# A change to a kernel

A Trainium2 kernel in Tile for eight cores. Each change is traced through the code before it is run; then its result is given, and at the end why.

## The inputs

From the reference program:

~~~python
kernel_name = 'mk_xattn_seq_d1_seqx_r4_d19f26'
~~~

The reference program's inputs, by name, type and shape, before any split over the cores:

~~~text
x: bfloat16 [32, 256, 256]
ctx_768: bfloat16 [32, 120, 192]
L0_xattn_wq1: bfloat16 [256, 1024]
L0_xattn_wk1: bfloat16 [256, 1024]
L0_xattn_wv1: bfloat16 [256, 1024]
L0_xattn_wo1: bfloat16 [1024, 256]
L0_xattn_bo1: bfloat16 [256]
L0_xattn_g1: bfloat16 [256]
L0_xattn_b1: bfloat16 [256]
L0_xattn_wq2: bfloat16 [256, 1024]
L0_xattn_wk2: bfloat16 [192, 1024]
L0_xattn_wv2: bfloat16 [192, 1024]
L0_xattn_wo2: bfloat16 [1024, 256]
L0_xattn_bo2: bfloat16 [256]
L0_xattn_g2: bfloat16 [256]
L0_xattn_b2: bfloat16 [256]
L0_xattn_w_ff1: bfloat16 [256, 2048]
L0_xattn_b_ff1: bfloat16 [2048]
L0_xattn_w_ff2: bfloat16 [1024, 256]
L0_xattn_b_ff2: bfloat16 [256]
L0_xattn_g3: bfloat16 [256]
L0_xattn_b3: bfloat16 [256]
~~~

## The kernel

This version passes the check below.

~~~python
import concourse.bass as bass
import concourse.tile as tile
from concourse import mybir
from concourse.libnrt import ArmIdentity, PhysicalAddress, get_dma_mask_from_physical, logical_to_physical_core_id
from concourse.masks import make_identity
BF = mybir.dt.bfloat16
F32 = mybir.dt.float32
I32 = mybir.dt.int32
ACT = mybir.ActivationFunctionType
ALU = mybir.AluOpType
AX = mybir.AxisListType
P = "L0_xattn_"
NB = 4
NV = 2
H = 16
SK2 = 120
EPS = 1e-5
SCALE = 64 ** -0.5
GROUPS = [list(range(8))]
PE = mybir.EngineType.PE
RLO, RHI = 2.0**-100, 2.0**100
WARM, WARM2 = 10, 1
ARMS = 512
def routes():
    table, incs = [], set()
    for k in range(ARMS):
        arm = ArmIdentity(k, n=ARMS)
        r = arm.logical % 8
        phys = logical_to_physical_core_id(arm.logical - r, arm.node_id_4, trn_type="TRN2")
        mask = get_dma_mask_from_physical(k % 128, phys)
        incs.add((r, bin(mask).count("1")))
        table.append((r, PhysicalAddress.from_phys(phys, node_id=arm.node_id_4), mask))
    assert len(incs) == 8, incs
    return table, sum(n for r, n in incs if r)
ROUTE, NSEND = routes()
ORDER = """
    L1.0// cT1/a/0 cT0/a/1 W//2 KF.2// KR.2/a/ KF.3// KR.3/a/ X1.0// pA//3 H1.0//0 KF.0// KR.0/a/ L1.1// KF.1// Q.0.0/a/2
    X1.1// Q.0.2/a/1 Q.0.3/a/3 K.0.0/a/0 Q.0.1/a/2 K.0.2/a/1 V.0.1.0/a/3 H1.1//0 K.0.1/a/2 KR.1/a/ Q.1.0/v/1 K.0.3/a/3
    L1.2// V.0.1.1/a/0 pB//2 S1.0.0// V.0.0.0/v/1 K.1.0/v/3 X1.2// Q.1.1/a/0 VF.1//21 VR.1/av/ S1.0.1// V.1.1.0/v/3
    A1.0.0//02 V.0.0.1/a/1 Q.1.3/a/3 VF.0//02 S1.0.2// L1.3// VR.0/vv/ H1.2//1 V.1.0.1/a/3 V.1.0.0/a/0 S1.0.3// K.1.2/v/2
    A1.0.1//31 K.2.0/a/0 V.1.1.1/v/2 A1.0.3//31 Q.1.2/a/0 X1.3// S1.1.0// Q.2.0/v/2 A1.0.2//30 C1.0// Q.2.3/a/1 K.2.1/a/2
    K.1.1/a/3 H1.3//1 S1.1.2// V.2.1.1/v/0 K.1.3/v/2 Q.2.1/a/3 Q.2.2/a/1 T1.0.0/va/02 S1.1.1// T1.0.1/vv/31 A1.1.0//02
    O1.0.0//3 S1.1.3// K.2.3/v/1 V.2.0.0/v/0 K.3.0/a/2 S1.2.0// A1.1.2//31 O1.0.1//0 A1.1.3//23 V.2.1.0/a/1 Q.3.0/a/0
    S1.2.1// X2.0// A1.1.1//12 C1.1// V.3.0.0/a/3 V.3.1.0/v/0 S1.3.0// T1.1.1/vv/12 A1.2.0//30 K.2.2/a/1 V.2.0.1/a/2
    H2.0//3 V.3.1.1/a/0 S1.2.2// T1.1.0/vv/12 Q.3.1/v/3 K.3.1/v/0 A1.2.1//12 S1.2.3// O1.1.0//3 K.3.2/a/0 A1.2.2//12
    A1.2.3//30 C1.2// S1.3.1// Q.3.2/v/1 A1.3.0//23 K.3.3/a/0 S1.3.2// T1.2.0/vv/12 Q.3.3/v/0 A1.3.1//31 O1.1.1//2
    S1.3.3// T1.2.1/vv/03 V.3.0.1/v/1 Q2.0.0/a/2 Q2.0.1/a/0 X2.1// A1.3.2//31 A1.3.3//20 C1.3// S2.0.0// H2.1//3 O1.2.0//1
    Q2.0.3/a/2 A2.0.0//03 O1.2.1//1 Q2.0.2/a/2 Q2.1.0/a/0 A2.0.1//31 S2.0.1// T1.3.1/vv/20 Q2.1.1/v/3 Q2.1.3/a/1 VF.2//20
    X2.2// VR.2/av/ T1.3.0/va/31 S2.1.0// H2.2//2 A2.0.3//03 O1.3.0//1 Q2.1.2/a/2 Q2.2.0/a/0 A2.0.2//31 C2.0// S2.1.1//
    A2.1.0//20 O1.3.1//3 T2.0.0/aa/12 A2.1.2//03 Q2.2.2/a/1 X2.3// Q2.2.1/a/2 Q2.2.3/a/0 A2.1.1//31 S2.2.0// A2.1.3//20
    C2.1// O2.0.0//3 T2.0.1/aa/12 T2.1.1/vv/03 S2.2.1// H2.3//1 A2.2.0//20 O2.0.1//3 Q2.3.0/a/1 Q2.3.1/a/2 A2.2.3//03
    VF.3//12 VR.3/av/ T2.1.0/va/03 S2.3.0// X3.0// A2.2.1//12 O2.1.0//0 Q2.3.2/a/3 Q2.3.3/a/1 A2.2.2//20 C2.2// O2.1.1//3
    T2.2.1/av/12 T2.2.0/av/03 S2.3.1// H3.0//1 X3.1// A2.3.0//20 O2.2.0//3 F.0.0//1 F.0.1//2 F.0.2//0 O2.2.1//3 F.0.3//1
    F.0.4//2 F.0.5//0 F.0.6//3 F.0.7//1 H3.1//2 Y.0.0//0 A2.3.2//31 F.1.0//2 F.1.1//0 X3.2// F.1.2//3 F.1.3//1 F.1.4//2
    F.1.5//0 F.1.6//3 H3.2//1 F.1.7//2 Y.0.1//0 A2.3.3//31 Y.1.0//2 A2.3.1//03 C2.3// F.2.0//1 F.2.1//2 F.2.2//0 F.2.3//3
    T2.3.0/av/12 F.2.4//0 T2.3.1/av/31 O2.3.0//2 O2.3.1//0 F.2.5//3 F.2.6//1 X3.3// F.2.7//2 Y.1.1//0 Y.2.0//3 H3.3//1
    Y.2.1//2 F.3.0//0 F.3.1//3 F.3.2//1 F.3.3//2 F.3.4//0 F.3.5//3 G.3.0.3//12 Y.3.0//0 G.3.1.3//31 Y.3.1//2
""".split()
def input_shard_spec():
    ax = ("core_a", "core_b", "hbm")
    return {"x": (ax, None, None), "ctx_768": (ax, None, None)}
def kernel(tc, ins, outs):
    nc = tc.nc
    x, ctxd, out = ins["x"], ins["ctx_768"], outs[0]
    W = {k[len(P):]: v for k, v in ins.items() if k.startswith(P)}
    import contextlib
    es = contextlib.ExitStack()
    with es:
        const = es.enter_context(tc.sbuf_pool(name="const", bufs=1))
        work = es.enter_context(tc.sbuf_pool(name="work", bufs=2))
        ps = es.enter_context(tc.psum_pool(name="ps", bufs=2))
        xs = const.tile([128, NB, 2, 256], BF, name="xs")
        rowsA = const.tile([4, 128], BF, name="rowsA")
        rowsB = const.tile([24, 128], BF, name="rowsB")
        ctx = const.tile([SK2, NB, 192], BF, name="ctx")
        wkv2_t = const.tile([128, 4096], BF, name="wkv2")
        wqk1_t = const.tile([128, 4096], BF, name="wqk1")
        def half(t, i):
            return t[:, i * 2048 : (i + 1) * 2048].rearrange("p (c n) -> p c n", c=2)
        wkv2 = {n: (wkv2_t[:, i * 1536 : i * 1536 + 1024], wkv2_t[:, i * 1536 + 1024 : i * 1536 + 1536]) for i, n in enumerate(["wk2", "wv2"])}
        wq1, wk1 = half(wqk1_t, 0), half(wqk1_t, 1)
        wvq_t = const.tile([128, 4096], BF, name="wvq")
        wv1, wq2 = half(wvq_t, 0), half(wvq_t, 1)
        v1_t = const.tile([128, NV * 2 * H * 65], BF, name="v1")
        v1_all = v1_t[:].rearrange("p (i t h d) -> p i t h d", i=NV, t=2, h=H)
        v1 = [v1_all[:, i] for i in range(NV)]
        Gs = [t[:, 0:4096].rearrange("p (r f) -> p r f", r=8) for t in (wkv2_t, wqk1_t, wvq_t, v1_t)]
        def load_x(b, e=nc.sync):
            e.dma_start(out=xs[:, b], in_=x[b].rearrange("(p t) d -> p t d", t=2))
        def load_to(dst, name, kp, e=nc.sync):
            e.dma_start(out=dst, in_=W[name][:, :].rearrange("(c p) n -> p c n", p=kp))
        def load_w(name, kp, kc, n):
            t = const.tile([kp, kc, n], BF, name=name)
            load_to(t[:], name, kp)
            return t
        def load_again():
            for n, t in (("wq1", wq1), ("wk1", wk1), ("wv1", wv1), ("wq2", wq2)):
                load_to(t, n, 128, nc.gpsimd)
            nc.vector.memset(v1_all[:, :, :, :, 64:65], 1.0)
        wz = const.tile([128, 256], BF, name="wz")
        nc.vector.memset(wz[:], 0.0)
        ident = const.tile([128, 128], BF, name="ident")
        make_identity(nc, ident[:])
        mhalf = const.tile([128, 2], F32, name="mhalf")
        nc.gpsimd.memset(mhalf[:], -0.5)
        ones = const.tile([128, 1], F32, name="ones")
        nc.gpsimd.memset(ones[:], 1.0)
        nc.sync.dma_start(out=ctx[:], in_=ctxd[:, :, :].flatten().rearrange("(p t d) -> p t d", t=NB, d=192))
        cT = const.tile([128, 2, NB * SK2], BF, name="cT")
        def load_kv2(n):
            full, rest = wkv2[n]
            nc.sync.dma_start(out=full[:, 0:512], in_=W[n][64:192, 0:512])
            nc.sync.dma_start(out=full[:, 512:1024], in_=W[n][0:128, 512:1024])
            nc.sync.dma_start(out=rest[0:64, :], in_=W[n][0:64, 0:512])
            nc.sync.dma_start(out=rest[64:128, :], in_=W[n][128:192, 512:1024])
        load_x(0, nc.scalar)
        load_kv2("wk2")
        for i, n in enumerate(["g1", "b1"]):
            nc.gpsimd.dma_start(out=rowsA[2 * i : 2 * i + 2, :], in_=W[n][:].rearrange("(c p) -> c p", p=128))
        load_to(wq1, "wq1", 128, nc.gpsimd)
        load_to(wk1, "wk1", 128, nc.gpsimd)
        load_x(1)
        load_to(wv1, "wv1", 128)
        load_kv2("wv2")
        for i, n in enumerate(["g2", "b2", "g3", "b3"]):
            nc.sync.dma_start(out=rowsB[2 * i : 2 * i + 2, :], in_=W[n][:].rearrange("(c p) -> c p", p=128))
        nc.sync.dma_start(out=rowsB[8:24, :], in_=W["b_ff1"][:].rearrange("(c p) -> c p", p=128))
        bvec = {}
        for n in ["bo1", "bo2", "b_ff2"]:
            t = const.tile([128, 256], BF, name="bc_" + n)
            nc.sync.dma_start(out=t[:], in_=W[n][:].unsqueeze(0).to_broadcast([128, 256]))
            bvec[n] = t
        load_x(2)
        load_x(3)
        wo1 = load_w("wo1", 128, 8, 256)
        load_to(wq2, "wq2", 128)
        wo2 = load_w("wo2", 128, 8, 256)
        wf1 = load_w("w_ff1", 128, 2, 2048)
        wf2 = load_w("w_ff2", 128, 8, 256)
        pcolA = const.tile([128, 4], F32, name="pcolA")
        pcolB = const.tile([128, 24], F32, name="pcolB")
        def pc(i):
            return pcolA[:, i : i + 1] if i < 4 else pcolB[:, i - 4 : i - 3]
        rall = const.tile([128, 2, NB, 8, 4], F32, name="rall")
        side = {"evac": "a", "banks": [], "ring": 3, "S": 1}
        def evac(o, i):
            if side["evac"] == "v":
                nc.vector.tensor_copy(o, i)
            else:
                nc.scalar.copy(o, i)
        def mm_tile(shape, dt, name):
            if side["banks"]:
                k = side["banks"].pop(0)
            else:
                k = side["ring"]
                side["ring"] = (k + 1) % 4
            return ps.tile(shape, dt, name=name, tag=f"mm{k}", bufs=1)
        def s_tile():
            side["S"] ^= 1
            return ps.tile([128, 2, 2, 256], F32, name="S", tag=f"S{side['S']}", bufs=1)
        v2 = const.tile([SK2, NB, H, 65], BF, name="v2")
        nc.vector.memset(v1_all[:, :, :, :, 64:65], 1.0)
        nc.vector.memset(v2[:, :, :, 64:65], 1.0)
        k2T = const.tile([128, 8, NB * SK2], BF, name="k2T")
        def u_warm(n):
            pw = mm_tile([128, 2, 256], F32, "pw")
            for k in range(n):
                nc.tensor.matmul(pw[:, k % 2, :], lhsT=wz[:, 0:128], rhs=wz[:], start=True, stop=True)
        def u_pcol(k):
            r, n = (rowsA, 4) if k == 0 else (rowsB, 24)
            pt = mm_tile([128, n], BF, "pt")
            nc.tensor.transpose(pt[:], r[:], ident[0:n, 0:n])
            nc.vector.tensor_copy(pcolA[:] if k == 0 else pcolB[:], pt[:])
        T = {}
        def ln_stats(src, key, t):
            if (key, "st") not in T:
                nb = 4 if key[0] == "h1" else 2
                T[key, "st"] = work.tile([128, 2, 6], F32, name="st", bufs=6)
                T[key, "mv"] = work.tile([128, 2, 2], F32, name="mv", bufs=6)
                T[key, "rs"] = work.tile([128, 2], F32, name="rs", bufs=6)
                T[key, "xn"] = work.tile([128, 2, 256], BF, name="xn" + key[0], bufs=nb)
            st, mv = T[key, "st"], T[key, "mv"]
            nc.vector.bn_stats(st[:, t, :], src[:, t, :])
            nc.vector.bn_aggr(mv[:, t, :], st[:, t, :])
        def ln_rstd(key):
            mv, rs = T[key, "mv"], T[key, "rs"]
            nc.gpsimd.tensor_scalar(rs[:], mv[:, :, 1], EPS, None, ALU.add)
            nc.gpsimd.tensor_tensor(rs[:], rs[:], mhalf[:], ALU.pow)
        def u_xn(src, key, bias=None):
            mv, rs, xn = T[key, "mv"], T[key, "rs"], T[key, "xn"]
            for t in range(2):
                nc.vector.tensor_scalar(xn[:, t, :], src[:, t, :], mv[:, t, 0:1], rs[:, t : t + 1], ALU.subtract, ALU.mult)
            if bias:
                nc.gpsimd.tensor_tensor(src[:], src[:], bvec[bias][:].unsqueeze(1).to_broadcast([128, 2, 256]), ALU.add)
        def u_hT(key, gi):
            xn = T[key, "xn"]
            tr = mm_tile([128, 2, 256], BF, "trh")
            for c in range(2):
                for t in range(2):
                    nc.tensor.transpose(tr[:, c, t * 128 : (t + 1) * 128], xn[:, t, c * 128 : (c + 1) * 128], ident[:])
            hT = work.tile([128, 2, 256], BF, name="hT", bufs=6)
            for c in range(2):
                nc.vector.tensor_scalar(
                    hT[:, c, :], tr[:, c, :], pc(4 * gi + c), pc(4 * gi + 2 + c), ALU.mult, ALU.add
                )
            T[key, "hT"] = hT
        def u_projT(w, hkey, okey, m2):
            hT = T[hkey, "hT"]
            if okey not in T:
                T[okey] = work.tile([128, 8, 256], BF, name=okey[0], bufs=2)
            o = T[okey]
            pm = mm_tile([128, 2, 256], F32, "pm")
            for mi in range(2):
                m = m2 * 2 + mi
                for c in range(2):
                    nc.tensor.matmul(pm[:, mi, :], lhsT=w[:, c, m * 128 : (m + 1) * 128], rhs=hT[:, c, :], start=c == 0, stop=c == 1)
            evac(o[:, m2 * 2 : m2 * 2 + 2, :], pm[:])
        def u_v1(b, t, hf):
            hT = T[("h1", b), "hT"]
            pm = mm_tile([128, 512], F32, "pv")
            for c in range(2):
                nc.tensor.matmul(pm[:], lhsT=hT[:, c, t * 128 : (t + 1) * 128], rhs=wv1[:, c, hf * 512 : (hf + 1) * 512], start=c == 0, stop=c == 1)
            evac(v1[b % NV][:, t, hf * 8 : hf * 8 + 8, 0:64], pm[:].rearrange("p (h d) -> p h d", d=64))
        def u_cT(c):
            tr = mm_tile([128, NB, SK2], BF, "trc")
            for t in range(NB):
                nc.tensor.transpose(tr[:, t, :], ctx[:, t, c * 64 : c * 64 + 128], ident[0:SK2, 0:SK2])
            evac(cT[:, c, :].rearrange("p (b t s) -> p t b s", b=NB, t=NB), tr[:].rearrange("p t (b s) -> p t b s", b=NB))
        def kv2_full(key, shapes, ops, w):
            if key[0] == "pk2":
                S = s_tile()
                T["S", *key] = S[:].rearrange("p i k n -> p i (k n)")[:, :, 0 : NB * SK2]
                T[key] = [T["S", *key][:, i] for i in range(2)]
            else:
                T[key] = [mm_tile(shapes, F32, key[0]) for _ in range(2)]
            for i, pm in enumerate(T[key]):
                lhsT, rhs = ops(w[0], cT[:, 1 - i, :], i * 512)
                nc.tensor.matmul(pm[:], lhsT=lhsT, rhs=rhs, start=True, stop=False)
        def kv2_rest(key, ops, w):
            for i, pm in enumerate(T[key]):
                rows = slice(i * 64, i * 64 + 64)
                lhsT, rhs = ops(w[1][rows], cT[rows, i, :], 0)
                nc.tensor.matmul(pm[:], lhsT=lhsT, rhs=rhs, start=False, stop=True)
            return T[key]
        def k2_ops(m):
            return lambda w, c, at: (w[:, at + m * 128 : at + (m + 1) * 128], c)
        def v2_ops(b):
            return lambda w, c, at: (c[:, b * SK2 : (b + 1) * SK2], w[:, at : at + 512])
        def u_k2f(m):
            kv2_full(("pk2", m), [128, NB * SK2], k2_ops(m), wkv2["wk2"])
        def u_k2r(m):
            kv2_rest(("pk2", m), k2_ops(m), wkv2["wk2"])
            evac(k2T[:].rearrange("p (i m) n -> p i m n", i=2)[:, :, m, :], T["S", "pk2", m])
        def u_v2f(b):
            kv2_full(("pv2", b), [SK2, 512], v2_ops(b), wkv2["wv2"])
        def u_v2r(b):
            engs = side["evac"]
            for hf, pm in enumerate(kv2_rest(("pv2", b), v2_ops(b), wkv2["wv2"])):
                side["evac"] = engs[hf % len(engs)]
                evac(v2[:, b, hf * 8 : hf * 8 + 8, 0:64], pm[:].rearrange("p (h d) -> p h d", d=64))
        def norm_pairs(Os, Osb, ai, b, j0):
            for k, O in enumerate(Os):
                nc.vector.reciprocal(rall[:, ai, b, j0 + k, :], O[:, :, 64])
            for k, O in enumerate(Os):
                j = j0 + k
                nc.vector.tensor_tensor(
                    Osb[:, :, j * 128 : (j + 1) * 128].rearrange("p t (h d) -> p h t d", h=2),
                    O[:, :, 0:64].rearrange("p (h t) d -> p h t d", h=2),
                    rall[:, ai, b, j, :].rearrange("p (h t) -> p h t", h=2).unsqueeze(3).to_broadcast([128, 2, 2, 64]),
                    ALU.mult,
                )
        def add_bias(src, n, key):
            t = work.tile([128, 2, 256], F32, name=key[0], bufs=2)
            nc.gpsimd.tensor_tensor(t[:], src, bvec[n][:].unsqueeze(1).to_broadcast([128, 2, 256]), ALU.add)
            T[key] = t
        def u_OT(okey, t):
            Osb = T[okey]
            trs = [mm_tile([128, 8, 64], BF, "tro") for _ in range(2)]
            for m in range(8):
                for r, tr in enumerate(trs):
                    rows = slice(r * 64, r * 64 + 64)
                    nc.tensor.transpose(tr[:, m, :], Osb[rows, t, m * 128 : (m + 1) * 128], ident[rows, rows])
            OT = work.tile([128, 8, 128], BF, name="OT", bufs=4)
            T[okey, "OT", t] = OT
            engs = side["evac"]
            for r, tr in enumerate(trs):
                side["evac"] = engs[r % len(engs)]
                evac(OT[:, :, r * 64 : r * 64 + 64], tr[:])
        def u_oproj(okey, wo, reskey, xkey, lnkey, t):
            OT = T[okey, "OT", t]
            if xkey not in T:
                T[xkey] = work.tile([128, 2, 256], F32, name=xkey[0], bufs=4)
            pm = mm_tile([128, 256], F32, "po")
            for m in range(8):
                nc.tensor.matmul(pm[:], lhsT=OT[:, m, :], rhs=wo[:, m, :], start=m == 0, stop=m == 7)
            xo = T[xkey]
            nc.vector.tensor_tensor(xo[:, t, :], pm[:], T[reskey][:, t, :], ALU.add)
            ln_stats(xo, lnkey, t)
            if t == 1:
                ln_rstd(lnkey)
        def S1(b, j):
            kT, qT = T["kT", b], T["qT", b]
            S = s_tile()
            for kt in range(2):
                for h in range(2):
                    hp = slice(h * 64, h * 64 + 64)
                    nc.tensor.matmul(S[:, h, kt, :], lhsT=kT[hp, j, kt * 128 : (kt + 1) * 128], rhs=qT[hp, j, :], start=True, stop=True)
            PT = work.tile([128, 2, 2, 256], BF, name="PT", bufs=8)
            nc.scalar.activation(PT[:], S[:], ACT.Exp, scale=SCALE)
            return PT
        def exact_rows(S, ncol, n):
            mx = work.tile([128, 2], F32, name="mx", bufs=2)
            nc.vector.tensor_reduce(mx[:, 0:ncol], S, AX.X, ALU.max)
            nc.vector.tensor_scalar(mx[:, 0:ncol], mx[:, 0:ncol], -SCALE, None, ALU.mult)
            Pq = work.tile([128, 2, 256], BF, name="Pq", bufs=2)
            for i in range(ncol):
                nc.scalar.activation(Pq[:, i, 0:n], S[:, i, :], ACT.Exp, bias=mx[:, i : i + 1], scale=SCALE)
            return Pq
        def S1_exact(b, j):
            kT, qT = T["kT", b], T["qT", b]
            PT = work.tile([128, 2, 2, 256], BF, name="PT", bufs=8)
            for h in range(2):
                hp = slice(h * 64, h * 64 + 64)
                S = s_tile()
                for qt in range(2):
                    nc.tensor.matmul(S[:, 0, qt, :], lhsT=qT[hp, j, qt * 128 : (qt + 1) * 128], rhs=kT[hp, j, :], start=True, stop=True)
                Pq = exact_rows(S[:, 0], 2, 256)
                tr = mm_tile([128, 2, 256], BF, "trp")
                for qt in range(2):
                    for kt in range(2):
                        nc.tensor.transpose(tr[:, kt, qt * 128 : (qt + 1) * 128], Pq[:, qt, kt * 128 : (kt + 1) * 128], ident[:])
                nc.vector.tensor_copy(PT[:, h], tr[:])
            return PT
        def S2_exact(b, j2):
            qT = T["q2T", b]
            PT = work.tile([128, 2, 2, 256], BF, name="PT", bufs=8)
            for jj in range(2):
                j = j2 * 2 + jj
                for h in range(2):
                    hp = slice(h * 64, h * 64 + 64)
                    S = s_tile()
                    for qt in range(2):
                        nc.tensor.matmul(
                            S[:, 0, qt, 0:SK2],
                            lhsT=qT[hp, j, qt * 128 : (qt + 1) * 128],
                            rhs=k2T[hp, j, b * SK2 : (b + 1) * SK2],
                            start=True,
                            stop=True,
                        )
                    Pq = exact_rows(S[:, 0, :, 0:SK2], 2, SK2)
                    tr = mm_tile([128, 2, 256], BF, "trp")
                    for qt in range(2):
                        nc.tensor.transpose(tr[0:SK2, 0, qt * 128 : (qt + 1) * 128], Pq[:, qt, 0:SK2], ident[:])
                    nc.vector.tensor_copy(PT[0:SK2, h, jj, :], tr[0:SK2, 0, :])
            return PT
        def AV1(b, j, PT):
            if ("O1", b) not in T:
                T["O1", b] = work.tile([128, 2, 1024], BF, name="Osb", bufs=4)
            v = v1[b % NV]
            O = mm_tile([128, 4, 65], F32, "O")
            for h in range(2):
                for qt in range(2):
                    for kt in range(2):
                        nc.tensor.matmul(
                            O[:, h * 2 + qt, :], lhsT=PT[:, h, kt, qt * 128 : (qt + 1) * 128], rhs=v[:, kt, 2 * j + h, :], start=kt == 0, stop=kt == 1
                        )
            return O
        def S2(b, j2):
            qT = T["q2T", b]
            S = s_tile()
            for jj in range(2):
                j = j2 * 2 + jj
                for h in range(2):
                    hp = slice(h * 64, h * 64 + 64)
                    nc.tensor.matmul(S[0:SK2, h, jj, :], lhsT=k2T[hp, j, b * SK2 : (b + 1) * SK2], rhs=qT[hp, j, :], start=True, stop=True)
            PT = work.tile([128, 2, 2, 256], BF, name="PT", bufs=8)
            nc.scalar.activation(PT[0:SK2], S[0:SK2], ACT.Exp, scale=SCALE)
            return PT
        def AV2(b, j, PT):
            if ("O2", b) not in T:
                T["O2", b] = work.tile([128, 2, 1024], BF, name="Osb", bufs=4)
            O = mm_tile([128, 4, 65], F32, "O")
            for h in range(2):
                for qt in range(2):
                    nc.tensor.matmul(
                        O[:, h * 2 + qt, :], lhsT=PT[0:SK2, h, j % 2, qt * 128 : (qt + 1) * 128], rhs=v2[:, b, 2 * j + h, :], start=True, stop=True
                    )
            return O
        def u_ff1(b, m):
            hT = T[("h3", b), "hT"]
            if ("at", b) not in T:
                T["at", b] = work.tile([128, 8, 256], BF, name="at", bufs=2)
            at = T["at", b]
            pm = mm_tile([128, 2, 256], F32, "pf")
            for gi in (1, 0):
                for c in range(2):
                    nc.tensor.matmul(
                        pm[:, gi, :], lhsT=wf1[:, c, gi * 1024 + m * 128 : gi * 1024 + (m + 1) * 128], rhs=hT[:, c, :], start=c == 0, stop=c == 1
                    )
            ge = work.tile([128, 256], BF, name="ge", bufs=3)
            nc.scalar.activation(ge[:], pm[:, 1, :], ACT.Gelu, bias=pc(20 + m))
            nc.vector.scalar_tensor_tensor(at[:, m, :], pm[:, 0, :], pc(12 + m), ge[:], ALU.add, ALU.mult)
        def u_ff1_half(b, t, p):
            hT = T[("h3", b), "hT"]
            if ("at", b) not in T:
                T["at", b] = work.tile([128, 8, 256], BF, name="at", bufs=2)
            at = T["at", b]
            q = slice(t * 128, t * 128 + 128)
            pms = []
            for i in range(2):
                m = 2 * p + i
                pm = mm_tile([128, 2, 128], F32, "pg")
                pms.append(pm)
                for gi in (1, 0):
                    for c in range(2):
                        nc.tensor.matmul(
                            pm[:, gi, :], lhsT=wf1[:, c, gi * 1024 + m * 128 : gi * 1024 + (m + 1) * 128], rhs=hT[:, c, q], start=c == 0, stop=c == 1
                        )
            for i, pm in enumerate(pms):
                m = 2 * p + i
                ge = work.tile([128, 128], BF, name="geh", bufs=6)
                nc.scalar.activation(ge[:], pm[:, 1, :], ACT.Gelu, bias=pc(20 + m))
                nc.vector.scalar_tensor_tensor(at[:, m, q], pm[:, 0, :], pc(12 + m), ge[:], ALU.add, ALU.mult)
        def u_ff2(b, t):
            at = T["at", b]
            if ("y", b) not in T:
                T["y", b] = work.tile([128, 512], BF, name="y", bufs=4)
            pm = mm_tile([128, 256], F32, "py")
            for m in range(8):
                nc.tensor.matmul(pm[:], lhsT=at[:, m, t * 128 : (t + 1) * 128], rhs=wf2[:, m, :], start=m == 0, stop=m == 7)
            nc.vector.tensor_tensor(T["y", b][:, t * 256 : (t + 1) * 256], pm[:], T["x2", b][:, t, :], ALU.add)
        def send(cc, k, b, gi, lo, hi):
            G, y, recv, sent = Gs[gi][:, :, lo:hi], T["y", b][:, lo:hi], cc.sems[k], cc.sems[-1]
            for arm in tc.SwitchCoreId([mybir.EngineType.Pool], n=ARMS):
                r, dst, mask = ROUTE[int(arm)]
                if r == 0:
                    cc.wait_inc(recv, NSEND, acquire=[G], block_collective=k == 2 * NB)
                    continue
                cc.remote_dma(G[:, r], y, remote_sem=recv, pid=dst.pnc, routing_id=dst.rid, dma_engine_mask=mask, local_sem=sent)
                if k == 2 * NB:
                    ys = [T["y", i][:] for i in range(NB)]
                    cc.wait_inc(sent, k * bin(mask).count("1"), acquire_for_writing=ys, block_collective=True)
        def store_own(b, gi, lo, hi):
            o = out[:, :, :].rearrange("(r b) (p t) d -> b r p (t d)", b=NB, t=2)[b, 0]
            nc.sync.dma_start(out=o[:, lo:hi], in_=T["y", b][:, lo:hi])
        def store(b, gi, lo, hi):
            o = out[:, :, :].rearrange("(r b) (p t) d -> b p r (t d)", b=NB, t=2)[b]
            nc.sync.dma_start(out=o[:, 1:, lo:hi], in_=Gs[gi][:, 1:, lo:hi])
        flag = const.tile([1, 1], I32, name="flag")
        least = const.tile([1, 1], F32, name="least")
        ok = const.tile([128, 3, 32], F32, name="ok")
        nc.gpsimd.memset(ok[:, 0, :], 1.0)
        fall = const.tile([128, 8, 32], F32, name="fall")
        def u_ok(ai, b):
            r = rall[:, ai, b].rearrange("p j c -> p (j c)")
            nc.gpsimd.tensor_scalar(ok[:, 1, :], r, RLO, None, ALU.is_ge)
            nc.gpsimd.tensor_scalar(ok[:, 2, :], r, RHI, None, ALU.is_le)
            for i in (1, 2):
                nc.gpsimd.tensor_tensor(ok[:, 0, :], ok[:, 0, :], ok[:, i, :], ALU.mult)
        def send_flag(cc):
            recv = cc.sems[0]
            inc = cc.remote_dma_broadcast_einops(fall[:], ok[:, 0, :], remote_sem=recv, repeat="R p f -> S p R f")
            cc.wait_inc(recv, inc, acquire=[fall[:]])
        def u_flag():
            for n in (4, 2, 1):
                nc.gpsimd.tensor_tensor(fall[:, 0:n], fall[:, 0:n], fall[:, n : 2 * n], ALU.mult)
        def u_flag2():
            pm = mm_tile([1, 32], F32, "pflag")
            nc.tensor.matmul(pm[:], lhsT=ones[:], rhs=fall[:, 0, :], start=True, stop=True)
            nc.vector.tensor_reduce(least[:], pm[:], AX.X, ALU.min)
            nc.vector.tensor_scalar(flag[:], least[:], -1.0, 128.0, ALU.mult, ALU.add)
        def exact_again():
            T.clear()
            load_again()
            for b in range(NB):
                for u in ["L1", "X1", "H1"] + [f"{p}.{m}" for p in ("Q", "K") for m in range(4)] + [f"V.{t}.{h}" for t in range(2) for h in range(2)]:
                    U[with_batch(u, b)]()
                for p in range(4):
                    for j in (2 * p, 2 * p + 1):
                        T["P1", b, j] = S1_exact(b, j)
                    a1(b, p)
                for u in ["T1.0", "T1.1", "O1.0", "O1.1", "X2", "H2"] + [f"Q2.{m}" for m in range(4)]:
                    U[with_batch(u, b)]()
                for p in range(4):
                    T["P2", b, p] = S2_exact(b, p)
                    a2(b, p)
                for u in ["T2.0", "T2.1", "O2.0", "O2.1", "X3", "H3"] + [f"F.{m}" for m in range(8)] + ["Y.0", "Y.1"]:
                    U[with_batch(u, b)]()
                G = Gs[0]
                with tc.collective(replica_groups=GROUPS, shared_outs=[G], sems=1) as cc:
                    (recv,) = cc.sems
                    inc = cc.remote_dma_broadcast_einops(G, T["y", b][:], remote_sem=recv, repeat="R p f -> S p R f")
                    cc.wait_inc(recv, inc, acquire=[G])
                nc.gpsimd.dma_start(out=out[:, :, :].rearrange("(r b) (p t) d -> b p r (t d)", b=NB, t=2)[b], in_=G)
        def l1(b):
            for t in range(2):
                ln_stats(xs[:, b], ("h1", b), t)
            ln_rstd(("h1", b))
        def s1(b, g):
            for j in (2 * g, 2 * g + 1):
                T["P1", b, j] = S1(b, j)
        def s2(b, g):
            for j2 in (2 * g, 2 * g + 1):
                T["P2", b, j2] = S2(b, j2)
        def a1(b, p):
            if p == 0:
                add_bias(xs[:, b], "bo1", ("res1", b))
            Os = [AV1(b, j, T["P1", b, j]) for j in (2 * p, 2 * p + 1)]
            norm_pairs(Os, T["O1", b], 0, b, 2 * p)
        def a2(b, p):
            Os = [AV2(b, j, T["P2", b, p]) for j in (2 * p, 2 * p + 1)]
            norm_pairs(Os, T["O2", b], 1, b, 2 * p)
        unchecked = {(ai, b) for ai in range(2) for b in range(NB)}
        def check(ai, b):
            if (ai, b) in unchecked:
                unchecked.remove((ai, b))
                u_ok(ai, b)
        U = {"W": lambda: u_warm(WARM2), "cT0": lambda: u_cT(0), "cT1": lambda: u_cT(1), "pA": lambda: u_pcol(0), "pB": lambda: u_pcol(1)}
        def unit(name, f, *args):
            U[name] = lambda: f(*args)
        for m in range(8):
            if m < 4:
                unit(f"KF.{m}", u_k2f, m)
                unit(f"KR.{m}", u_k2r, m)
        for b in range(NB):
            unit(f"L1.{b}", l1, b)
            for ai in range(2):
                unit(f"C{ai + 1}.{b}", check, ai, b)
            unit(f"X1.{b}", u_xn, xs[:, b], ("h1", b))
            U[f"X2.{b}"] = lambda b=b: u_xn(T["x1", b], ("h2", b), "bo2")
            U[f"X3.{b}"] = lambda b=b: u_xn(T["x2", b], ("h3", b), "b_ff2")
            for i in range(3):
                unit(f"H{i + 1}.{b}", u_hT, (f"h{i + 1}", b), i)
            for m in range(4):
                unit(f"Q.{b}.{m}", u_projT, wq1, ("h1", b), ("qT", b), m)
                unit(f"K.{b}.{m}", u_projT, wk1, ("h1", b), ("kT", b), m)
                unit(f"Q2.{b}.{m}", u_projT, wq2, ("h2", b), ("q2T", b), m)
                unit(f"S1.{b}.{m}", s1, b, m)
            for t in range(2):
                unit(f"S2.{b}.{t}", s2, b, t)
                for hf in range(2):
                    unit(f"V.{b}.{t}.{hf}", u_v1, b, t, hf)
                unit(f"T1.{b}.{t}", u_OT, ("O1", b), t)
                unit(f"T2.{b}.{t}", u_OT, ("O2", b), t)
                unit(f"O1.{b}.{t}", u_oproj, ("O1", b), wo1, ("res1", b), ("x1", b), ("h2", b), t)
                unit(f"O2.{b}.{t}", u_oproj, ("O2", b), wo2, ("x1", b), ("x2", b), ("h3", b), t)
                unit(f"Y.{b}.{t}", u_ff2, b, t)
                for p in range(4):
                    unit(f"G.{b}.{t}.{p}", u_ff1_half, b, t, p)
            unit(f"VF.{b}", u_v2f, b)
            unit(f"VR.{b}", u_v2r, b)
            for p in range(4):
                unit(f"A1.{b}.{p}", a1, b, p)
                unit(f"A2.{b}.{p}", a2, b, p)
            for m in range(8):
                unit(f"F.{b}.{m}", u_ff1, b, m)
        def with_batch(u, b):
            p, *rest = u.split(".")
            return ".".join([p, str(b), *rest])
        names = [u.split("/")[0] for u in ORDER]
        attention_done = max(i for i, u in enumerate(names) if u[:2] in ("A1", "A2"))
        half_f = [i for i, u in enumerate(names) if u[0] == "G"]
        ys = [i for i, u in enumerate(names) if u[0] == "Y"]
        turns = [names[i].split(".")[1] for i in ys if names[i].endswith(".1")]
        pieces, sent = [], 0
        with tc.manual_schedule(engines={PE, mybir.EngineType.Activation, mybir.EngineType.DVE, mybir.EngineType.Pool, mybir.EngineType.SP}), contextlib.ExitStack() as exchange:
            cc = None
            u_warm(WARM)
            for i, u in enumerate(ORDER):
                _, evacs, banks = u.split("/")
                side["evac"], side["banks"] = evacs or "a", [int(k) for k in banks]
                if names[i] == f"F.{turns[2]}.0":
                    u_flag()
                U[names[i]]()
                if i == attention_done:
                    for ai, b in sorted(unchecked):
                        check(ai, b)
                    cc = exchange.enter_context(
                        tc.collective(replica_groups=GROUPS, shared_outs=[fall[:], *Gs], sems=2 * NB + 2, alternate_barrier_sems=True)
                    )
                    send_flag(cc)
                if u[0] == "Y":
                    _, b, t = names[i].split(".")
                    pieces.append((int(b), turns.index(b), int(t) * 256, int(t) * 256 + 256))
                if cc:
                    for piece in pieces[sent:]:
                        sent += 1
                        send(cc, sent, *piece)
            u_flag2()
            for arm in tc.SwitchCoreId([mybir.EngineType.SP], n=ARMS):
                if ROUTE[int(arm)][0] == 0:
                    for piece in pieces[:-2]:
                        store_own(*piece)
                        store(*piece)
                    for piece in pieces[-2:]:
                        store_own(*piece)
                    for piece in pieces[-2:]:
                        store(*piece)
            bad = nc.values_load(flag[0:1, 0:1], skip_runtime_bounds_check_because="a count of partitions", min_val=0, max_val=128)
        side["evac"] = "a"
        with tc.If(bad > 0):
            exact_again()
~~~

## The check

Each version is built for the chip and then run in the instruction-level simulator with its race detector on. The run must end, and the outputs must be finite and agree with the reference within bounds. A version can fail by a data race, a semaphore race, a deadlock, NaN or inf, wrong values, a read of memory that it has not written, or a refusal by the build. The simulator fills memory that was never written with NaN and refuses most reads of bytes that still belong to an earlier tile. Tile gives a tile its slot at its first write; tiles of one tag take their slots in the order in which the code first writes them, while other ready work may be reordered; a deadlock over slots is found when the kernel is built.

## Change 1, to the kernel above

~~~diff
--- before.py
+++ after.py
@@ -34,27 +34,28 @@
     return table, sum(n for r, n in incs if r)
 ROUTE, NSEND = routes()
 ORDER = """
-    L1.0// cT1/a/0 cT0/a/1 W//2 KF.2// KR.2/a/ KF.3// KR.3/a/ X1.0// pA//3 H1.0//0 KF.0// KR.0/a/ L1.1// KF.1// Q.0.0/a/2
-    X1.1// Q.0.2/a/1 Q.0.3/a/3 K.0.0/a/0 Q.0.1/a/2 K.0.2/a/1 V.0.1.0/a/3 H1.1//0 K.0.1/a/2 KR.1/a/ Q.1.0/v/1 K.0.3/a/3
-    L1.2// V.0.1.1/a/0 pB//2 S1.0.0// V.0.0.0/v/1 K.1.0/v/3 X1.2// Q.1.1/a/0 VF.1//21 VR.1/av/ S1.0.1// V.1.1.0/v/3
-    A1.0.0//02 V.0.0.1/a/1 Q.1.3/a/3 VF.0//02 S1.0.2// L1.3// VR.0/vv/ H1.2//1 V.1.0.1/a/3 V.1.0.0/a/0 S1.0.3// K.1.2/v/2
-    A1.0.1//31 K.2.0/a/0 V.1.1.1/v/2 A1.0.3//31 Q.1.2/a/0 X1.3// S1.1.0// Q.2.0/v/2 A1.0.2//30 C1.0// Q.2.3/a/1 K.2.1/a/2
-    K.1.1/a/3 H1.3//1 S1.1.2// V.2.1.1/v/0 K.1.3/v/2 Q.2.1/a/3 Q.2.2/a/1 T1.0.0/va/02 S1.1.1// T1.0.1/vv/31 A1.1.0//02
-    O1.0.0//3 S1.1.3// K.2.3/v/1 V.2.0.0/v/0 K.3.0/a/2 S1.2.0// A1.1.2//31 O1.0.1//0 A1.1.3//23 V.2.1.0/a/1 Q.3.0/a/0
-    S1.2.1// X2.0// A1.1.1//12 C1.1// V.3.0.0/a/3 V.3.1.0/v/0 S1.3.0// T1.1.1/vv/12 A1.2.0//30 K.2.2/a/1 V.2.0.1/a/2
-    H2.0//3 V.3.1.1/a/0 S1.2.2// T1.1.0/vv/12 Q.3.1/v/3 K.3.1/v/0 A1.2.1//12 S1.2.3// O1.1.0//3 K.3.2/a/0 A1.2.2//12
-    A1.2.3//30 C1.2// S1.3.1// Q.3.2/v/1 A1.3.0//23 K.3.3/a/0 S1.3.2// T1.2.0/vv/12 Q.3.3/v/0 A1.3.1//31 O1.1.1//2
-    S1.3.3// T1.2.1/vv/03 V.3.0.1/v/1 Q2.0.0/a/2 Q2.0.1/a/0 X2.1// A1.3.2//31 A1.3.3//20 C1.3// S2.0.0// H2.1//3 O1.2.0//1
-    Q2.0.3/a/2 A2.0.0//03 O1.2.1//1 Q2.0.2/a/2 Q2.1.0/a/0 A2.0.1//31 S2.0.1// T1.3.1/vv/20 Q2.1.1/v/3 Q2.1.3/a/1 VF.2//20
-    X2.2// VR.2/av/ T1.3.0/va/31 S2.1.0// H2.2//2 A2.0.3//03 O1.3.0//1 Q2.1.2/a/2 Q2.2.0/a/0 A2.0.2//31 C2.0// S2.1.1//
-    A2.1.0//20 O1.3.1//3 T2.0.0/aa/12 A2.1.2//03 Q2.2.2/a/1 X2.3// Q2.2.1/a/2 Q2.2.3/a/0 A2.1.1//31 S2.2.0// A2.1.3//20
-    C2.1// O2.0.0//3 T2.0.1/aa/12 T2.1.1/vv/03 S2.2.1// H2.3//1 A2.2.0//20 O2.0.1//3 Q2.3.0/a/1 Q2.3.1/a/2 A2.2.3//03
-    VF.3//12 VR.3/av/ T2.1.0/va/03 S2.3.0// X3.0// A2.2.1//12 O2.1.0//0 Q2.3.2/a/3 Q2.3.3/a/1 A2.2.2//20 C2.2// O2.1.1//3
-    T2.2.1/av/12 T2.2.0/av/03 S2.3.1// H3.0//1 X3.1// A2.3.0//20 O2.2.0//3 F.0.0//1 F.0.1//2 F.0.2//0 O2.2.1//3 F.0.3//1
-    F.0.4//2 F.0.5//0 F.0.6//3 F.0.7//1 H3.1//2 Y.0.0//0 A2.3.2//31 F.1.0//2 F.1.1//0 X3.2// F.1.2//3 F.1.3//1 F.1.4//2
-    F.1.5//0 F.1.6//3 H3.2//1 F.1.7//2 Y.0.1//0 A2.3.3//31 Y.1.0//2 A2.3.1//03 C2.3// F.2.0//1 F.2.1//2 F.2.2//0 F.2.3//3
-    T2.3.0/av/12 F.2.4//0 T2.3.1/av/31 O2.3.0//2 O2.3.1//0 F.2.5//3 F.2.6//1 X3.3// F.2.7//2 Y.1.1//0 Y.2.0//3 H3.3//1
-    Y.2.1//2 F.3.0//0 F.3.1//3 F.3.2//1 F.3.3//2 F.3.4//0 F.3.5//3 G.3.0.3//12 Y.3.0//0 G.3.1.3//31 Y.3.1//2
+    L1.0// cT1/a/0 cT0/a/1 W//2 pA//3 KF.0// KR.0/a/ KF.1// X1.0// KR.1/a/ H1.0//0 KF.2// KR.2/a/ KF.3// L1.1// Q.0.0/a/2
+    Q.0.3/a/1 KR.3/a/ K.0.0/v/3 K.0.3/a/0 K.0.2/a/2 X1.1// Q.0.2/a/1 Q.0.1/a/3 V.0.1.0/a/0 H1.1//2 S1.0.0// K.0.1/v/1
+    V.0.1.1/v/3 L1.3// Q.1.0/a/0 S1.0.3// K.1.0/v/2 V.0.0.0/v/1 pB//3 Q.1.2/a/0 L1.2// S1.0.1// V.1.0.0/v/2 VF.3//13
+    Q.1.3/a/0 VR.3/av/ S1.0.2// V.0.0.1/v/2 A1.0.0//01 X1.2// K.1.2/a/3 V.1.1.1/a/2 Q.1.1/a/0 A1.0.1//13 S1.1.0// H1.2//2
+    A1.0.3//01 V.1.1.0/a/3 K.2.0/a/2 S1.1.2// K.1.1/v/0 A1.0.2//13 X1.3// V.1.0.1/a/2 Q.2.0/a/0 S1.1.1// T1.0.1/vv/12
+    Q.2.3/v/3 K.1.3/v/0 A1.1.0//12 V.2.1.1/a/3 S1.1.3// T1.0.0/vv/01 V.2.1.0/v/3 V.2.0.0/v/2 H1.3//0 VF.2//13 VR.2/av/
+    S1.2.0// K.2.1/v/2 K.2.2/v/0 K.2.3/a/1 Q.3.0/a/3 A1.1.3//20 O1.0.0//1 A1.1.2//32 K.3.0/a/0 S1.2.3// A1.1.1//10
+    Q.2.2/a/3 O1.0.1//2 Q.2.1/a/1 V.2.0.1/a/0 A1.2.0//32 Q.3.3/a/1 S1.2.1// T1.1.0/vv/03 K.3.2/v/2 V.3.1.0/v/1
+    T1.1.1/av/03 S1.2.2// X2.0// A1.2.3//21 V.3.0.0/a/0 O1.1.0//3 H2.0//2 A1.2.2//10 S1.3.0// O1.1.1//3 Q.3.1/a/2
+    A1.2.1//10 X2.1// K.3.1/a/3 K.3.3/a/2 A1.3.0//10 S1.3.1// C1.0// Q2.0.0/v/3 Q.3.2/v/2 V.3.0.1/a/1 T1.2.1/va/03
+    S1.3.3// T1.2.0/vv/21 V.3.1.1/v/0 A1.3.1//32 Q2.0.1/a/1 H2.1//0 S1.3.2// A1.3.3//31 O1.2.0//2 VF.0//03 VR.0/av/
+    S2.0.0// A1.3.2//12 O1.2.1//0 Q2.1.0/a/3 Q2.0.2/a/1 A2.0.0//20 Q2.0.3/a/3 Q2.1.3/a/1 Q2.1.1/a/2 X2.2// A2.0.1//03
+    S2.0.1// T1.3.0/vv/12 Q2.1.2/v/0 H2.2//3 VF.1//12 VR.1/av/ S2.1.0// A2.0.3//03 O1.3.0//1 T1.3.1/aa/20 A2.1.0//31
+    S2.1.1// A2.0.2//20 O1.3.1//3 Q2.2.0/a/1 A2.1.1//20 Q2.2.1/a/3 Q2.2.2/a/1 A2.1.2//23 Q2.2.3/a/0 X2.3// T2.0.1/av/12
+    T2.0.0/va/30 S2.2.0// A2.1.3//12 H2.3//3 O2.0.0//0 T2.1.0/aa/12 S2.2.1// A2.2.0//30 O2.0.1//1 C1.3// Q2.3.0/a/2
+    A2.2.2//30 O2.1.0//1 Q2.3.1/a/2 T2.1.1/va/30 X3.0// Q2.3.2/a/1 Q2.3.3/a/2 A2.2.3//30 S2.3.0// A2.2.1//12 H3.0//3
+    O2.1.1//0 T2.2.0/aa/12 S2.3.1// T2.2.1/vv/30 A2.3.0//12 O2.2.0//3 A2.3.1//01 X3.1// F.0.0//2 F.0.1//3 F.0.2//0
+    O2.2.1//1 F.0.3//2 F.0.4//3 C2.1// H3.1//0 C2.2// F.0.5//1 F.0.6//2 F.0.7//3 F.1.0//0 Y.0.0//1 A2.3.3//23 C1.2//
+    F.1.1//0 Y.0.1//1 A2.3.2//23 F.1.2//0 C1.1// F.1.3//1 T2.3.0/av/23 X3.2// F.1.4//0 F.1.5//1 O2.3.0//2 T2.3.1/aa/30
+    F.1.6//1 H3.2//2 F.1.7//3 O2.3.1//0 Y.1.0//1 F.2.0//2 F.2.1//3 F.2.2//0 C2.0// X3.3// F.2.3//1 F.2.4//2 Y.1.1//3
+    H3.3//0 F.2.5//1 F.2.6//2 F.2.7//3 F.3.0//0 F.3.1//1 Y.2.0//2 G.3.0.3//30 F.3.2//1 C2.3// F.3.3//2 F.3.4//3 F.3.5//0
+    Y.2.1//1 Y.3.0//2 G.3.1.3//30 Y.3.1//1
 """.split()
 def input_shard_spec():
     ax = ("core_a", "core_b", "hbm")
@@ -207,7 +208,7 @@
         def u_projT(w, hkey, okey, m2):
             hT = T[hkey, "hT"]
             if okey not in T:
-                T[okey] = work.tile([128, 8, 256], BF, name=okey[0], bufs=2)
+                T[okey] = work.tile([128, 8, 256], BF, name=okey[0], bufs=3)
             o = T[okey]
             pm = mm_tile([128, 2, 256], F32, "pm")
             for mi in range(2):
@@ -289,7 +290,7 @@
         def u_oproj(okey, wo, reskey, xkey, lnkey, t):
             OT = T[okey, "OT", t]
             if xkey not in T:
-                T[xkey] = work.tile([128, 2, 256], F32, name=xkey[0], bufs=4)
+                T[xkey] = work.tile([128, 2, 256], F32, name=xkey[0], bufs={"x1": 3, "x2": 4}[xkey[0]])
             pm = mm_tile([128, 256], F32, "po")
             for m in range(8):
                 nc.tensor.matmul(pm[:], lhsT=OT[:, m, :], rhs=wo[:, m, :], start=m == 0, stop=m == 7)
~~~

### Trace

1. Hunks in order.
 - ORDER is rewritten: it touches the sequence of every unit, the PSUM tags `mm0`..`mm3` and `S0`/`S1`, the evacuation engines, and the first and last access of every `work` tile.
 - `u_projT`: `bufs=2` becomes `bufs=3`, for tags `qT`, `kT` and `q2T`; each slot is 8·256·2 = 4096 B per partition.
 - `u_oproj`: tag `x1` goes from 4 slots to 3, tag `x2` stays at 4; each slot is 2·256·4 = 2048 B.

2. Data order in ORDER, first units. `pA` stands before `H1.0`, so `pcolA` is written before `pc(0)` is read. `S1.0.0` needs `Q.0.0` and `K.0.0`, both earlier. `S1.0.3`, `S1.0.1` and `S1.0.2` each follow their own Q and K. `A1.0.0` needs `V.0.0.0` and `V.0.1.0`, which precede it; `A1.0.3` needs `V.0.0.1` and `V.0.1.1`, also earlier. `pB` precedes `H2.0`.

3. Middle units. Does `V.2.*` overwrite `v1[0]` while batch 0 still reads it? The first, `V.2.1.1`, stands after `A1.0.0, .1, .3, .2`. `V.3.1.0` stands after the last A1.1 unit, `A1.1.1`. That closes. `T1.b` follows all four `A1.b` for each b, and `T2.b` all four `A2.b`. `VR.3, VR.2, VR.0, VR.1` each precede the A2 units of their batch. `ln_rstd` runs at `t == 1`, and every `O1.b.0`/`O2.b.0` precedes its `.1`.

4. Last units and exchange. The Y order is 0.0, 0.1, 1.0, 1.1, 2.0, 2.1, 3.0, 3.1, so `turns` is 0,1,2,3. The last A unit is `A2.3.2`, after `Y.0.1`; two pieces are pending when the collective opens and are sent then. All readers of `wkv2`, `wqk1`, `wvq` and `v1` are earlier. `F.2.0`, where `u_flag()` runs, follows it. C1.1, C1.2, C2.0 and C2.3 that have not been reached are done by `for ai, b in sorted(unchecked)`; their later units find nothing in `unchecked`. `G.3.0.3` precedes `Y.3.0` and `G.3.1.3` precedes `Y.3.1`; F.3.0 to F.3.5 give m = 0..5 and G gives 6, 7. Ten semaphores, eight pieces: `cc.sems[0]`, `[1..8]`, `[-1]`. This place holds.

5. PSUM banks held across units. `VF.3//13 Q.1.3/a/0 VR.3` leaves banks 1 and 3 alone between VF and VR. VF.2, VF.0 and VF.1 are followed at once by their VR. Between KF.3 and KR.3 stand only L1.1, Q.0.0 and Q.0.3, which take no `s_tile()`. Every A, T and G unit names two distinct banks. No conflict here.

6. Space, since the q/k/q2 tags grow by 3·4096 = 12288 B and `x1` shrinks by 2048 B.
 - const: xs 4096, rows 512, ctx 1536, three weight tiles 24576, v1 8320, wz 512, ident 256, mhalf and ones 64, cT 1920, bc 1536, wo1/wo2/wf1/wf2 20480, pcol 128, rall 1024, v2 8320, k2T 7680, flag and least 64, ok 384, fall 1024: 82432.
 - work: st/mv/rs 768, xn 8192, hT 6144, qT/kT/q2T 36864, res1 4096, OT 8192, x1 6144, x2 8192, PT 16384, mx 64, Pq 2048, Osb 16384, ge and geh 3072, at 8192, y 4096: 128832.
 - Total 211264 B. The Trainium skill's page "SBUF — State Buffer" gives about 208 KiB usable after the descriptor scratch, 212992 B. It fits by about 1,600 B, on the printed tiles. With four `x1` slots it would be 213312 B, over the limit.

7. Do three slots carry `x1`? A tile `("x1", b)` is first written in `O1.b.0` by `nc.vector.tensor_tensor(xo[:, t, :], pm[:], T[reskey][:, t, :], ALU.add)`. Its last reads are in `O2.b.0` and `O2.b.1`, whose unit passes `("x1", b)` as `reskey`. `X2.b` reads and rewrites it in between.
 - O1.0.0 takes slot 0, O1.1.0 slot 1, O1.2.0 slot 2.
 - O1.3.0 needs a fourth slot. It stands in `A2.0.3 O1.3.0 T1.3.1 A2.1.0`.
 - The first release of any `x1` tile comes after `O2.0.1`, which stands two lines further: `T2.0.0/va/30 S2.2.0// ... O2.0.0//0 ... O2.0.1//1`.
 So at O1.3.0 all four tiles are live and there are three slots.

8. Could O2.0.1 be moved ahead of O1.3.0? The loop runs under `tc.manual_schedule` with `EngineType.DVE` and PE in the set, so DVE keeps the written order: the add of O1.3.0 waits for the add of O2.0.1, which stands behind it on the same engine. Even with DVE free, the bank order blocks it. `O1.3.0//1` holds `mm1` (`bufs=1`) until its add reads `pm`. `T2.0.1/av/12` then needs `mm1`, first written after it in code order, and `O2.0.1` needs `T[okey, "OT", 1]` from T2.0.1. The cycle is: x1[3] slot → O2.0.1 → T2.0.1 → mm1 → O1.3.0's add → x1[3] slot. It does not depend on timing.

9. The other grown tags. `q2T` with three slots: Q2.3.0 would reuse batch 0's tile, whose last reader S2.0.1 is earlier. `qT`: Q.3.0 reuses batch 0's tile after S1.0.2, the last S1.0 unit; `kT`: K.3.0 likewise. These close. `x2` has four slots for four batches, and so does `Osb` up to O1.3; O2.0 takes batch 0's slot at A2.0.0, after T1.0.0 and T1.0.1. `res1` has two slots: batch 2's first write is in A1.2.0, and batch 0's last read is O1.0.1, earlier on that line; batch 3's is in A1.3.0, after O1.1.1. These hold.

10. Weighing. Space fits by a narrow margin and data order holds everywhere traced. The fault met first is the `x1` slot cycle, certain on every schedule, since four live tiles share three slots and the release lies behind the waiter. It is a slot deadlock, to be found when the kernel is built.

Verdict before the run: it deadlocks (chance of passing: 3 in 100).

### Result

The version deadlocked.

~~~text
concourse.bass_interp.DeadlockException: Deadlock detected!
Tile x1_1606 (needed by I-1616, InstTensorTensor from kernel.py::298) is waiting for a slot of tag 'x1' (without tag= or offset=, a tile's tag is its name) of pool 'work' (bufs=3); all of that tag's slots are held by x1_1073, x1_1383, x1_821.
Tile O_1650 (needed by I-1651, InstMatmult from kernel.py::386) is waiting for a slot of tag 'mm1' of pool 'ps' (bufs=1); all of that tag's slots are held by po_1607.
If the tiles on a line above must be live at the same time, raise bufs= for their tag or give some of them another tag.
Core 0, ins I-1621, InstBNStats from kernel.py::184 deadlocked waiting for instruction I-1616, InstTensorTensor from kernel.py::298 to complete in instruction I-1621
Core 0, ins I-1622, InstBNStatsAggregate from kernel.py::185 deadlocked waiting for instruction I-1621, InstBNStats from kernel.py::184 to complete in instruction I-1622
Core 0, ins I-1652, InstMatmult from kernel.py::386 deadlocked waiting for instruction I-1651, InstMatmult from kernel.py::386 to start in instruction I-1652
Core 0, ins I-1653, InstMatmult from kernel.py::386 deadlocked waiting for instruction I-1652, InstMatmult from kernel.py::386 to start in instruction I-1653
Core 0, ins I-1655, InstReciprocal from kernel.py::264 deadlocked waiting for instruction I-1622, InstBNStatsAggregate from kernel.py::185 to start in instruction I-1655
Core 0, ins I-1656, InstReciprocal from kernel.py::264 deadlocked waiting for instruction I-1651
~~~

## Trying a fix

Steps 7 and 8 found this fault: `x1_1606` is O1.3.0's tile, and `x1_821`, `x1_1073`, `x1_1383` hold the three slots. `O_1650` waits on `mm1` behind `po_1607`. `x1` needs four slots; step 6 leaves no room beside four for `x2`, which can share three.

~~~diff
--- before.py
+++ after.py
@@ -291,5 +291,5 @@
             OT = T[okey, "OT", t]
             if xkey not in T:
-                T[xkey] = work.tile([128, 2, 256], F32, name=xkey[0], bufs={"x1": 3, "x2": 4}[xkey[0]])
+                T[xkey] = work.tile([128, 2, 256], F32, name=xkey[0], bufs={"x1": 4, "x2": 3}[xkey[0]])
             pm = mm_tile([128, 256], F32, "po")
             for m in range(8):
~~~

O1.3.0 now gets a fourth `x1` slot. O2.3.0 reuses batch 0's `x2`, last read by Y.0.1, which ORDER places earlier, so that wait points backwards. Both slots are 2048 B, so the total stays 211264 B and the grown q/k tags keep three slots. The exact path handles one batch at a time. The remaining risk is a fault in the new order that the deadlock hid; the recounted PT, OT, Osb and res1 slots all close. Chance of passing: 90 in 100.

The patched version passed the check.

The run confirms that four `x1` slots end the deadlock and that three `x2` slots suffice, though it was not made on a chip. The patch cures the fault at an unchanged space total, keeping the new ORDER and the third q/k slots. It gives up the fourth `x2` slot, so O2.3.0's add has to wait for Y.0.1's last read of batch 0's tile.

## Why change 1 failed

Tiles live at the same time need as many slots as there are of them, when the units that would release one stand behind the waiter in the kept order. The rule comes from the message and from `tc.manual_schedule` over DVE and PE. Before the change, `bufs=4` gave each of the four `x1` tiles a slot of its own.

On a chip. The build stops while the instructions are being ordered, so no program exists and nothing reaches a chip.

The trace in hindsight. The forecast before the first run was right. Steps 7 and 8 decided it: the `x1` count, and the release that stands behind the waiter on DVE. The bank half of step 8 holds too, but leaves out a link: the next unit in ORDER to use `mm1` is `A2.1.0//31`, whose second tile is the message's `O_1650`; the `mm1` tile of T2.0.1 is first written behind it, and the loop closes.

Step 4 is false in "C1.1, C1.2, C2.0 and C2.3 that have not been reached": `C1.2` stands before `A2.3.2`, so only C1.1, C2.0 and C2.3 are left.

Step 6's total recounts to 211264 B. The patched version keeps that total and passed, which also bears out that the new order and the other grown tags raise no second fault in the check. Neither step 7 nor step 8 rested on left-out lines.

To carry over. When a change reorders units and lowers `bufs` of a tag, count, at each first write of a tile of that tag, the tiles written before it whose last use stands behind it on the same engine or depends on it; if they already fill the slots and the schedule keeps that engine's written order, the build deadlocks.
